# A change to a kernel

A Trainium2 kernel in raw Bass. Each change is traced through the code before it is run; then its result is given, and at the end why.

## The inputs

From the reference program:

~~~python
kernel_name = 'mk_prb_d2_jaxref_r4_862a79'
~~~

The reference program's inputs, by name, type and shape:

~~~text
L0_attn_x: float32 [2, 2048, 256]
L0_attn_Wqa: float32 [256, 64]
L0_attn_Wqb: float32 [64, 256]
L0_attn_Wkva: float32 [256, 32]
L0_attn_Wkvb: float32 [32, 128]
L0_attn_Wout: float32 [256, 256]
L0_attn_bout: float32 [256]
L0_ffn_Wg: float32 [256, 8]
L0_ffn_W_in: float32 [8, 256, 1024]
L0_ffn_W_out: float32 [8, 512, 256]
L1_attn_key_param: float32 [1, 32, 256]
L1_attn_Wq: float32 [256, 256]
L1_attn_bq: float32 [256]
L1_attn_Wk: float32 [256, 256]
L1_attn_bk: float32 [256]
L1_attn_Wv: float32 [256, 256]
L1_attn_bv: float32 [256]
L1_attn_Wo: float32 [256, 256]
L1_attn_bo: float32 [256]
L1_ffn_gate_w: float32 [8, 256]
L1_ffn_lb_bias: float32 [8]
L1_ffn_expert_gate_w: float32 [8, 128, 256]
L1_ffn_expert_up_w: float32 [8, 128, 256]
L1_ffn_expert_down_w: float32 [8, 256, 128]
L1_ffn_shared_gate_w: float32 [256, 256]
L1_ffn_shared_up_w: float32 [256, 256]
L1_ffn_shared_down_w: float32 [256, 256]
~~~

## The kernel

This version passes the check below. Parts that the changes do not touch are left out, as marked.

~~~python
from contextlib import ExitStack
import concourse.bass as bass
from concourse import mybir
F32 = mybir.dt.float32
F32R = mybir.dt.float32r
BF16 = mybir.dt.bfloat16
U32 = mybir.dt.uint32
ALU = mybir.AluOpType
ACT = mybir.ActivationFunctionType
AX = mybir.AxisListType
P = 128
B, S, E = 2, 2048, 256
NT = B * S
TILES = NT // P
EC = E // P
CH = 512
NCH = NT // CH
TPC = CH // P
H, KVH, D = 16, 4, 16
QL, KVL = 64, 32
NX, TOPK, F = 8, 2, 512
CAP = -(-TOPK * NT * 5 // (NX * 4))
SLOTS = NX * CAP
# ... lines 24 to 26 left out
LAT = QL + KVL
COMB = LAT + NX
NEG = -1.0e30
PARTS = 3
VW = 32
RUNS = ((0, 3), (3, 2), (5, 1))
STACK = 6 * D
HP = 2
HPAIRS = B * H // HP
TERMS = ((0, 0), (0, 1), (1, 0))
NQ = S // CH
QT = S // P
HEADS = B * H
def stack(d, q, k, n):
    head, cols = n % (H // HP) * HP, bass.ds(n // (H // HP) * S, S)
    for r, (g, m) in enumerate(RUNS):
        rows = slice(g * D, (g + m) * D)
        for h in range(HP):
            yield q[rows, h], d["q_parts"][0:m, bass.ds(head * D + h * D, D), cols].rearrange("a p n -> a p n")
        yield k[rows, :], d["k_parts"][r:r + 1, bass.ds(head // (H // KVH) * D, D), cols].to_broadcast([m, D, S])
def head_values(d, n):
    return d["v"][bass.ds(n // (H // HP) * NQ, NQ), bass.ds(n % (H // HP) // 2, 1)].rearrange("c o p n -> p (c o) n")
class Steps:
    def __init__(self, eng, sem):
        self.eng, self.sem, self.n = eng, sem, 0
# ... lines 52 to 56 left out
def latents(nc, d, s):
    with ExitStack() as ctx:
        def sb(name, shape, dt=F32):
            return ctx.enter_context(nc.sbuf_tensor(name, shape, dt))
        def pb(name, shape, dt=F32):
            return ctx.enter_context(nc.psum_tensor(name, shape, dt))
        def sem(name):
            return ctx.enter_context(nc.semaphore("lat_" + name))
# ... lines 65 to 73 left out
        cos = sb("cos", [P, S])
        sin = sb("sin", [P, S])
# ... lines 76 to 82 left out
        xn = [sb(f"xn{u}", [P, TPC, E]) for u in range(2)]
        xnT = [sb(f"xnT{u}", [P, EC, CH]) for u in range(2)]
        comb = [sb(f"comb{u}", [COMB, CH]) for u in range(2)]
        by_cos = [sb(f"by_cos{k}", [P, CH]) for k in range(3)]
        by_sin = [sb(f"by_sin{k}", [P, CH]) for k in range(3)]
        rot = [sb(f"rot{k}", [P, CH]) for k in range(3)]
        rest = [sb(f"rest{k}", [P, CH]) for k in range(3)]
        parts = [sb(f"parts{k}", [P, PARTS, CH], BF16) for k in range(3)]
        vtok = [sb(f"vtok{u}", [P, KVH, TPC, VW]) for u in range(2)]
        pT = pb("pT", [P, EC, CH])
        pC = pb("pC", [COMB, CH])
        pR = [pb(f"pR{m}", [P, 2, CH]) for m in range(2)]
# ... lines 95 to 125 left out
        ROUNDS = NCH // 2
        x_rows = d["x"].rearrange("b (c t p) e -> (b c) p t e", t=TPC, p=P)
        xn_rows = d["xn"].rearrange("(c t p) e -> c p t e", t=TPC, p=P)
        def one(ap, c):
            return ap[bass.ds(c, 1)].rearrange("o p t e -> (o p) t e")
        def rounds(eng, chunk):
            with eng.Fori(0, ROUNDS - 2) as j:
                for u in range(2):
                    chunk(2 * j + u, u, 4)
            for c in range(NCH - 4, NCH):
                chunk(c, c % 2, NCH - 1 - c)
        def rows_of(k):
            return P if k < 2 else KVH * D
        block = ctx.enter_context(nc.Block())
        @block.sync
        def _(sp):
# ... lines 142 to 151 left out
            def xn_store(c, u, load):
                sp.wait_ge(xn_ready, 4 * c + 4)
                if load:
                    sp.dma_start(x[u][:], one(x_rows, c + 2)).then_inc(x_in[u], 16)
                sp.dma_start(one(xn_rows, c), xn[u][:]).then_inc(xn_out[u], 16)
            def chunk(c, u, behind):
                if behind >= 2:
                    xn_store(c + 2, u, behind == 4)
                sp.wait_ge(vl_ready, 2 * c + 4)
                sp.dma_start(d["v"][bass.ds(c, 1)].rearrange("o h p n -> p (o h) n"),
                             vtok[u][:].rearrange("p h t n -> p h (t n)")).then_inc(v_out[u], 16)
                for k in range(PAIRS):
                    sp.wait_ge(low_ready, PAIRS * c + k + 1)
# ... lines 165 to 179 stand in the diff
            for u in range(2):
                sp.wait_ge(xn_out[u], 16 * (ROUNDS + 1))
                sp.wait_ge(v_out[u], 16 * (ROUNDS + 1))
            for k in range(PAIRS):
                sp.wait_ge(parts_out[k], 16 * (NCH + 1))
        @block.gpsimd
        def _(pool):
            def turned(c, k):
                pool.wait_ge(pair_used, 2 * (PAIRS * c + k) + 6)
                rows = rows_of(k)
                pool.tensor_tensor(rot[k][0:rows], by_cos[k][0:rows], by_sin[k][0:rows], ALU.add).then_inc(rot_ready, 1)
            def left(c, k):
                pool.wait_ge(high_ready, PAIRS * c + k + 1)
                rows = rows_of(k)
                pool.tensor_tensor(rest[k][0:rows], rot[k][0:rows], parts[k][0:rows, 0],
# ... lines 195 to 203 left out
        def _(act):
# ... lines 205 to 234 left out
            for dst, src in (
# ... lines 236 to 240 left out
            ):
                act.dma_start(dst, src).then_inc(weights_in, 16)
# ... lines 243 to 248 left out
            for dst, src in (
# ... lines 250 to 252 left out
            ):
                act.copy(dst, src).then_inc(swapped, 1)
# ... lines 255 to 259 left out
        def _(pe):
            def turn(c, u):
                pe.wait_ge(xn_ready, 4 * c + 4)
                pe.wait_ge(xnT_ready, 2 * c + 2)
                if not isinstance(c, int) or c:
                    pe.wait_ge(vl_ready, 2 * c)
                for t in range(TPC):
                    for k in range(EC):
                        ins = pe.transpose(pT[:, k, t * P:(t + 1) * P], xn[u][:, t, k * P:(k + 1) * P], ident[:])
# ... lines 269 to 275 left out
            def pair(c, u, k):
                n, m = PAIRS * c + k, (PAIRS * u + k) % 2
                pe.wait_ge(pair_used, 2 * n + 2)
                for a in range(2):
                    w = (wqb, wqb_swap)[a][:, k * P:(k + 1) * P] if k < 2 else (wk, wk_swap)[a][QL:LAT]
                    rows = slice(0, QL) if k < 2 else slice(QL, LAT)
                    ins = pe.matmul(pR[m][0:rows_of(k), a], w, comb[u][rows, :], start=True, stop=True)
# ... lines 283 to 312 left out
        def _(dve):
# ... lines 314 to 324 left out
            def normalise(c, u, x_loads):
# ... lines 326 to 329 left out
                for t in range(TPC):
                    dve.tensor_scalar(xn[u][:, t], x[u][:, t], mean_var[:, t, 0:1], rstd[:, t:t + 1],
                                      ALU.subtract, ALU.mult).then_inc(xn_ready, 1)
            def products(c, u, k):
                n, m = PAIRS * c + k, (PAIRS * u + k) % 2
                rows = rows_of(k)
                at = bass.ds(c % NQ * CH, CH)
                dve.wait_ge(pair_made, n + 1)
                dve.tensor_tensor(by_cos[k][0:rows], pR[m][0:rows, 0], cos[0:rows, at], ALU.mult).then_inc(pair_used, 1)
                dve.tensor_tensor(by_sin[k][0:rows], pR[m][0:rows, 1], sin[0:rows, at], ALU.mult).then_inc(pair_used, 1)
# ... lines 340 to 375 left out
def attention(nc, d, s):
    with ExitStack() as ctx:
        def sb(name, shape, dt=F32):
            return ctx.enter_context(nc.sbuf_tensor("at_" + name, shape, dt))
        def pb(name, shape, dt=F32):
            return ctx.enter_context(nc.psum_tensor("at_" + name, shape, dt))
# ... lines 382 to 396 stand in the diff
        junk = [sb(f"junk{i}", [P, CH], BF16) for i in range(4)]
        piece_max = sb("piece_max", [P, HP, QT, NQ])
        neg_max = sb("neg_max", [P, HP, QT])
        neg_rest = sb("neg_rest", [P, HP, QT])
        max_parts = sb("max_parts", [P, 2, HP, MR, HALF_T], BF16)
        max_rows = [sb(f"max_rows{i}", [HP * MR * HALF_T, P], BF16) for i in range(2)]
        wt = [sb(f"wt{i}", [P, CH]) for i in range(NE_)]
        raw = [sb(f"raw{i}", [P, CH]) for i in range(2)]
        xrow = [[sb(f"xrow{i}{k}", [P, E]) for k in range(2)] for i in range(2)]
        KT = TOPK * TILES
# ... lines 407 to 415 left out
        zeros = scratch(E)
        logits, gates = s["logits"], s["gates"]
        iota, below, ones = scratch(NX), scratch(P), scratch(KT)
# ... lines 419 to 427 left out
        loc, within, drop, slot, slot_low, slot_put, kept = (scratch(KT) for _ in range(7))
        FAR = float(1 << 20)
        pA = [pb(f"A{i}", [P, CH]) for i in range(NA)]
        pB = [pb(f"B{i}", [P, CH]) for i in range(NB)]
        pO = [pb(f"O{i}", [P, CH]) for i in range(2)]
        def pX_of(j):
            return pO[j % 2][:].rearrange("p (t n) -> p t n", t=TPC)
        def pM_of(b):
            return pA[b][0:HP * MR * HALF_T, 0:P // 2].bitcast(BF16)
# ... lines 437 to 443 stand in the diff
        exp_ready = sem("exp_ready")
        counted = sem("counted")
        counted_kept = sem("counted_kept")
        max_in = [sem(f"max_in{i}") for i in range(2)]
        a_made = sem("a_made")
        a_used = sem("a_used")
        max_step = sem("max_step")
        b_made = sem("b_made")
        wt_ready = sem("wt_ready")
        hidden = sem("hidden")
        wt_used = sem("wt_used")
# ... lines 455 to 457 left out
        xrow_in = [sem(f"xrow_in{i}") for i in range(2)]
        put = [sem(f"put{i}") for i in range(2)]
        A = [(i, 512 * m, min(512, P * (i + 1) - 512 * m)) for i in range(QT) for m in range(i // 4 + 1)]
        Bp = [(j, kt, max(0, kt - 4 * j) * P) for j in range(NQ) for kt in range(4 * j + 4)]
        NPC = len(A)
        assert len(Bp) == NPC
        HALF = sum(1 for a in A if a[0] < HALF_T)
        END = [sum(1 for b in Bp if b[0] <= j) for j in range(NQ)]
# ... lines 466 to 469 left out
        COUNT_AT = 12
        SHIFTS, CHOSEN, SLOTS_READY = 67, 71, 90
        BLANKS = SLOTS // P // 8
        PER_A = HP * NPC + 4
        PER_B = HP * NPC
# ... lines 475 to 481 stand in the diff
        def wait(eng, sm, v):
            if not isinstance(v, int) or v > 0:
                eng.wait_ge(sm, v)
        def pB_of(p, h, u):
            return pB[(HP * p + h + 2 * u) % NB]
        block = ctx.enter_context(nc.Block())
# ... lines 488 to 551 stand in the diff
                N = PER_B * n + HP * p + h
                block_ = wt[(HP * p + h) % NE_][:, q0:q0 + P]
                pool.wait_ge(wt_ready, N + 1)
                pool.affine_select(block_, block_, [[1, P]], ALU.is_ge, 0.0, base=0,
                                   channel_multiplier=-1).then_inc(hidden, 1)
            fetch(0)
            fetch(1)
            for n in range(HPAIRS):
                for p in range(NPC):
# ... lines 561 to 572 left out
                    elif n >= 4:
                        if p == END[1]:
                            dispatch(n)
                        if p == END[2] and n + 2 < HPAIRS:
# ... lines 577 to 580 left out
            for i in range(2):
                pool.wait_ge(put[i], 16 * 2 * TOPK * (HPAIRS // 2))
        @block.scalar
        def _(act):
            def raw_copy(n, j):
                G = NQ * n + j
                act.wait_ge(wt_used, PER_B * n + HP * END[j])
                wait(act, oT_made, G - 1)
                act.copy(raw[j % 2][:], pO[j % 2][:]).then_inc(o_ready, 1)
            def round_(n, u, first):
                for p in range(NPC):
                    j, kt, q0 = Bp[p]
                    for h in range(HP):
                        N = PER_B * n + HP * p + h
                        act.wait_ge(b_made, N + 1)
                        wait(act, wt_used, N - NE_ + 1)
                        act.activation(wt[(HP * p + h) % NE_][:, q0:CH], pB_of(p, h, u)[:, q0:CH], ACT.Exp,
                                       scale=D ** -0.5).then_inc(wt_ready, 1)
                    for jj in range(NQ):
                        late = jj == NQ - 1
                        if late and first:
# ... lines 602 to 608 stand in the diff
            round_(0, 0, True)
            act.wait_ge(route_step, SHIFTS)
            act.activation(shifted, shifted, ACT.Exp).then_inc(exp_ready, 1)
            act.activation(top_shift, top_shift, ACT.Exp).then_inc(exp_ready, 1)
            round_(1, 1, False)
            with act.Fori(1, HPAIRS // 2) as j:
                for u in range(2):
                    round_(2 * j + u, u, False)
# ... lines 617 to 631 stand in the diff
                wait(pe, a_used, N - NA + 1)
                pe.transpose(pM_of(b), max_parts[:, half].rearrange("p h a t -> p (h a t)"),
                             identb[:]).then_inc(a_made, 2)
# ... lines 635 to 649 stand in the diff
                if Bp[p4][1] == 0:
                    wait(pe, o_kept, NQ * n + j - 1)
                for p in range(p4, p4 + VG):
                    kt, q0 = Bp[p][1:]
                    for h in range(HP):
                        rows = slice(VW * (2 * h + kt % 2), VW * (2 * h + kt % 2 + 1))
                        late = kt == 1 and q0 > 0
# ... lines 657 to 663 stand in the diff
                G = NQ * n + j
                pe.wait_ge(o_ready, G + 1)
                for t in range(TPC):
                    ins = pe.transpose(pX_of(j)[:, t, :], raw[j % 2][:, t * P:(t + 1) * P], ident[:])
                ins.then_inc(oT_made, 1)
            def counts(n):
                slot = a_slot(COUNT_AT, HP - 1)
# ... lines 671 to 677 stand in the diff
                for p in range(NPC):
                    for h in range(HP):
# ... lines 680 to 686 stand in the diff
                            max_turn(n, 1, PER_A * (n + 1) + M1_SLOT, M1_SLOT % NA)
                        elif h == HP - 1 and p == M1_AT:
                            max_turn(n, 1, PER_A * (n + 1) + NA - 1, 0)
                        if h == HP - 1 and p == M0_AT and ahead:
                            max_turn(n + 1, 0, PER_A * (n + 1) + M0_SLOT, M0_SLOT % NA)
                        piece_b(n, u, p, h)
# ... lines 693 to 717 stand in the diff
            dve.memset(blank[:], 0.0).then_inc(filled, 1)
            dve.memset(piece_max[:], NEG).then_inc(filled, 1)
            dve.tensor_copy(identb[:], ident[:]).then_inc(filled, 1)
            dve.wait_ge(filled, 3)
            dve.wait_ge(consts_in, 16)
            def over_experts(ap):
                return ap.unsqueeze(len(ap.shape)).to_broadcast(list(ap.shape) + [NX])
            def choose(p):
# ... lines 726 to 747 left out
                elif p == 36:
                    dve.tensor_copy(belowb, below).then_inc(filled, 1)
            def place(p):
                if p == COUNT_AT:
                    slot_ = a_slot(COUNT_AT, HP - 1)
                    dve.wait_ge(counted, 2)
                    dve.tensor_copy(tile_before, pA[(slot_ + 1) % NA][:]).then_inc(counted_kept, 1)
                    dve.tensor_copy(tile_count, pA[(slot_ + 2) % NA][:]).then_inc(counted_kept, 1)
# ... lines 756 to 762 stand in the diff
                    dve.wait_ge(route_step, 79)
                    dve.tensor_tensor(run_count, run_count, tile_count, ALU.subtract).then_inc(route_step, 1)
                elif p == 22:
                    dve.wait_ge(route_step, 80)
                    dve.tensor_tensor(tile_before, run_count, tile_before, ALU.add).then_inc(route_step, 1)
# ... lines 768 to 773 left out
                elif p == 25:
# ... lines 775 to 777 left out
                    dve.scalar_tensor_tensor(slot, expert.rearrange("p k t -> p (k t)"), float(CAP), loc,
                                             ALU.mult, ALU.add).then_inc(route_step, 1)
                elif p == 27:
                    dve.wait_ge(route_step, 86)
                    dve.tensor_scalar(slot_low, slot, float(SLOTS - 1), None, ALU.min).then_inc(route_step, 1)
                    dve.tensor_tensor(slot_put, slot, drop, ALU.add).then_inc(route_step, 1)
# ... lines 784 to 814 left out
            def maximum(n, p, h):
                i, k0, w = A[p]
                slot = a_slot(p, h)
                diagonal = k0 + w == P * (i + 1)
                if diagonal:
                    wait(dve, a_used, PER_A * n + slot - 3)
                dve.wait_ge(a_made, PER_A * n + slot + 1)
                top = piece_max[:, h, i, k0 // CH:k0 // CH + 1]
                if diagonal:
                    ins = dve.tensor_tensor_reduce(junk[(HP * i + h) % 4][:, 0:w], pA[slot % NA][:, 0:w], hide[:, CH - w:CH], 1.0, NEG,
                                                   ALU.add, ALU.max, accum_out=top)
                else:
                    ins = dve.tensor_reduce(top, pA[slot % NA][:, 0:w], AX.X, ALU.max)
                ins.then_inc(a_used, 1)
            def max_copy(n, half, N, b):
                dve.wait_ge(a_made, N + 2)
                wait(dve, max_in[half], 32 * n)
                dve.tensor_copy(max_rows[half][:], pM_of(b)).then_inc(a_used, 2)
            def cut_max(n, half, step):
                t = slice(half * HALF_T, (half + 1) * HALF_T)
                base = CUTS * (2 * n + half)
                if step:
                    dve.wait_ge(max_step, base + step)
                if step == 0:
                    dve.wait_ge(a_used, PER_A * n + a_slot((HALF, NPC)[half] - 1, HP - 1) + 1)
                    ins = dve.tensor_reduce(neg_max[:, :, t], piece_max[:, :, t], AX.X, ALU.max, negate=True)
                elif step == 1:
                    ins = dve.tensor_copy(max_parts[:, half, :, 0], neg_max[:, :, t])
                elif step == 2:
                    ins = dve.tensor_tensor(neg_rest[:, :, t], neg_max[:, :, t], max_parts[:, half, :, 0], ALU.subtract)
                elif step == 3:
                    ins = dve.tensor_copy(max_parts[:, half, :, 1], neg_rest[:, :, t])
                else:
                    ins = dve.tensor_tensor(max_parts[:, half, :, 2], neg_rest[:, :, t], max_parts[:, half, :, 1],
                                            ALU.subtract)
                ins.then_inc(max_step, 1)
            def keep(n, j):
                dve.wait_ge(oT_made, NQ * n + j + 1)
                dst = attn[:, n // (H // HP) * QT + j * TPC:n // (H // HP) * QT + (j + 1) * TPC,
                           n % (H // HP) * HP:n % (H // HP) * HP + HP, :]
                src = pX_of(j).rearrange("p t (h a n) -> p t h n a", h=HP, n=VW)[:, :, :, 0:D + 1, :]
                dve.tensor_reduce(dst, src, AX.X, ALU.add).then_inc(o_kept, 1)
            CUT_1 = {k: k for k in range(CUTS)}
            CUT_0 = {HALF + k: k for k in range(CUTS)}
            def round_(n, ahead):
                for p in range(NPC):
                    if ahead:
                        for h in range(HP):
                            maximum(n + 1, p, h)
                    if n == 0:
                        choose(p)
                    elif n == 1:
                        place(p)
                    for jj in range(NQ):
                        late = jj == NQ - 1
                        if p == (END[jj] + LAG + VG) % NPC and not (late and n == 0):
                            keep(n - late, jj)
                    if p in CUT_1:
                        cut_max(n, 1, CUT_1[p])
                    if p == M1_AT and ahead:
                        max_copy(n, 1, PER_A * (n + 1) + M1_SLOT, M1_SLOT % NA)
                    elif p == M1_AT:
                        max_copy(n, 1, PER_A * (n + 1), 0)
                    if ahead and p in CUT_0:
                        cut_max(n + 1, 0, CUT_0[p])
                    if ahead and p == M0_AT:
                        max_copy(n + 1, 0, PER_A * (n + 1) + M0_SLOT, M0_SLOT % NA)
            for p in range(NPC):
                for h in range(HP):
                    maximum(0, p, h)
                if p == M1_AT:
                    dve.wait_ge(a_used, M1_SLOT)
# ... lines 887 to 894 left out
def layer1_weights(nc, d, s):
    with ExitStack() as ctx:
        def sb(name, shape, dt=F32):
            return ctx.enter_context(nc.sbuf_tensor("lw_" + name, shape, dt))
        def pb(name, shape, dt=F32):
            return ctx.enter_context(nc.psum_tensor("lw_" + name, shape, dt))
        def sem(name):
            return ctx.enter_context(nc.semaphore("lw_" + name))
# ... lines 903 to 919 left out
        zeros = sb("zeros", [P, P])
# ... lines 921 to 952 left out
        def _(sp):
# ... lines 954 to 959 left out
            ):
                sp.dma_start(dst, src, allow_slow_non_contiguous=True).then_inc(small_in, 16)
# ... lines 962 to 1038 left out
        def _(pool):
            for g in range(NQ):
                rows = slice(32 * g, 32 * g + NX)
# ... lines 1042 to 1074 left out
            st.did(dve.tensor_tensor(s["values"][:], values4[:].rearrange("p (g n) -> p g n", g=4),
                                     diag_v[:].rearrange("p a n -> p (a n)").unsqueeze(1).to_broadcast([P, 4, 4 * D]),
                                     ALU.mult))
# ... lines 1078 to 1090 left out
def experts(nc, d, s):
    with ExitStack() as ctx:
        def sb(name, shape, dt=F32):
            return ctx.enter_context(nc.sbuf_tensor("ex_" + name, shape, dt))
        def pb(name, shape, dt=F32):
            return ctx.enter_context(nc.psum_tensor("ex_" + name, shape, dt))
        def sem(name):
            return ctx.enter_context(nc.semaphore("ex_" + name))
# ... lines 1099 to 1138 left out
        def wait(eng, sm, v):
            if not isinstance(v, int) or v > 0:
                eng.wait_ge(sm, v)
# ... lines 1142 to 1162 left out
        def _(sp):
# ... lines 1164 to 1167 left out
            def rows(m, i):
                wait(sp, xT_made, m - 1)
                sp.dma_start(x[i][:], one(rows_in, m)).then_inc(x_loaded[i], 16)
            def round_(j, more):
                for i in range(PAIR):
                    m = PAIR * j + i
                    if i < PAIR - 2 or more:
                        rows(m + 2, i % 2)
                    if i % PER == 0 and (i < PER or more):
                        weights(2 * j + i // PER + 1)
# ... lines 1178 to 1184 left out
        def _(pe):
# ... lines 1186 to 1210 left out
            def round_(j, first, last):
                for i in range(PAIR):
                    m, w, b = PAIR * j + i, i // PER, i % 2
                    if i % PER == 0:
                        pe.wait_ge(w_low, CUTS * (2 * j + w) + CUTS_IN)
                    pe.wait_ge(xT_low, m + 1)
                    for f in range(FC):
                        hidden(m, b, w, f)
                        if f == 0 and not (last and i == PAIR - 1):
                            turn(m + 1, 1 - b)
                        if f == 1 and not (first and i == 0):
                            if i % PER == 1:
                                pe.wait_ge(w_low, CUTS * (2 * j + w + 1))
                            output(m - 1, 1 - b, (i - 1) % PAIR // PER)
# ... lines 1225 to 1239 left out
        def _(act):
# ... lines 1241 to 1261 left out
            def round_(j, first, last):
                for i in range(PAIR):
                    m, b = PAIR * j + i, i % 2
                    for f in range(FC):
                        gelus(m, f)
                        if f == 0 and not (last and i == PAIR - 1):
                            xT_copy(m + 1, 1 - b)
                        if f:
                            high(m, b, f - 1)
                        if f == 1 and not (first and i == 0):
                            keep(m - 1, 1 - b)
                        if f == 2 and not (first and i == 0):
                            store(m - 1, 1 - b)
                        if f == 2:
                            cuts(cut, j, i, last)
                    high(m, b, FC - 1)
# ... lines 1278 to 1289 left out
        def _(dve):
# ... lines 1291 to 1297 left out
            def round_(j, first, last):
                for i in range(PAIR):
                    m, b = PAIR * j + i, i % 2
                    for f in range(FC):
                        dve.wait_ge(act_ready, FC * m + f + 1)
                        if f == 0:
                            wait(dve, y_made, m - 1)
                        dve.tensor_tensor(h[b][:, f, :], act_a[f][:], pH[f][:, 1, :], ALU.mult).then_inc(h_ready, 1)
                        if f == 0 and not (last and i == PAIR - 1):
                            xT_rest(m + 1, 1 - b)
                        if f == 2:
                            cuts(cut, j, i, last)
# ... lines 1310 to 1316 left out
def mixing(nc, d, s):
    with ExitStack() as ctx:
        def sb(name, shape, dt=F32):
            return ctx.enter_context(nc.sbuf_tensor("mx_" + name, shape, dt))
        def pb(name, shape, dt=F32):
            return ctx.enter_context(nc.psum_tensor("mx_" + name, shape, dt))
        def sem(name):
            return ctx.enter_context(nc.semaphore("mx_" + name))
# ... lines 1325 to 1344 left out
        xn = [sb(f"xn{u}", [P, 2, E]) for u in range(2)]
        xnT = [sb(f"xnT{u}", [P, EC, 2 * P]) for u in range(2)]
        pA = [pb(f"A{u}", [P, EC, 2 * P]) for u in range(2)]
# ... lines 1348 to 1373 left out
        def wait(eng, sm, v):
            if not isinstance(v, int) or v > 0:
                eng.wait_ge(sm, v)
# ... lines 1377 to 1395 left out
        def _(pool):
            def tile(t, u):
# ... lines 1398 to 1402 left out
                for k in range(TOPK):
                    for w in range(2):
                        pool.indirect_dma_start(
                            out=ye[k][u][:, w, :], out_offset=None, in_=d["expert_out"],
                            in_offset=bass.IndirectOffsetOnAxis(ap=at_slot[u][:, k, w:w + 1], axis=0),
# ... lines 1408 to 1458 left out
        def _(act):
            def turned(t, u):
                act.wait_ge(aT_made, t + 1)
                wait(act, w_made, t - 1)
                act.copy(aT[u][:], pA[u][:]).then_inc(aT_ready, 1)
            def rest(t, u):
# ... lines 1465 to 1471 left out
                dst = d["x1nT"][:, :, bass.ds(t * 2 * P, 2 * P)].rearrange("k p n -> p k n")
                act.dma_start(dst, xnT[u][:]).then_inc(xnT_out[u], 16)
# ... lines 1474 to 1563 left out
def weighting(nc, d, s):
    with ExitStack() as ctx:
        def sb(name, shape, dt=F32):
            return ctx.enter_context(nc.sbuf_tensor("wg_" + name, shape, dt))
        def sem(name):
            return ctx.enter_context(nc.semaphore("wg_" + name))
# ... lines 1570 to 1572 left out
        ones = sb("ones", [P, P])
# ... lines 1574 to 1593 left out
        ones_ready = sem("ones_ready")
# ... lines 1595 to 1600 left out
        after = {}
# ... lines 1602 to 1615 left out
        def _(pool):
            pool.memset(ones[:], 1.0).then_inc(ones_ready, 1)
# ... lines 1618 to 1670 left out
        def _(act):
# ... lines 1672 to 1675 left out
            for t in range(TILES):
                c = t // TPC
                rows = slice(32 * (c % NQ), 32 * (c % NQ) + NX)
# ... lines 1679 to 1686 left out
        def _(pe):
# ... lines 1688 to 1692 left out
            pe.wait_ge(ones_ready, 1)
            pe.wait_ge(dve_step, after["sums"])
            pe.matmul(pS[:], ones[:], sums[:].rearrange("p a e -> p (a e)"), start=True, stop=True).then_inc(summed, 1)
def layer1(nc, d, s):
    with ExitStack() as ctx:
        def sb(name, shape, dt=F32):
            return ctx.enter_context(nc.sbuf_tensor("l1_" + name, shape, dt))
        def pb(name, shape, dt=F32):
            return ctx.enter_context(nc.psum_tensor("l1_" + name, shape, dt))
        def sem(name):
            return ctx.enter_context(nc.semaphore("l1_" + name))
# ... lines 1704 to 1725 left out
        pO = pb("O", [P, E])
# ... lines 1727 to 1769 left out
        def wait(eng, sm, v):
            if v > 0:
                eng.wait_ge(sm, v)
        block = ctx.enter_context(nc.Block())
        @block.sync
        def _(sp):
            sp.dma_start(z[1][:].rearrange("p t n -> p (t n)"), d["c_seg"]).then_inc(consts_in, 16)
            sp.dma_start(inv_k[:], d["c_inv_k"]).then_inc(consts_in, 16)
            def load(c):
                wait(sp, stored[c % 2], 16 * (c // 2))
                sp.dma_start(sumy[c % 2][:], xb_rows[c]).then_inc(base_in[c % 2], 16)
# ... lines 1781 to 1786 left out
            for u in range(2):
                sp.wait_ge(stored[u], 16 * (NCH // 2))
        @block.tensor
        def _(pe):
# ... lines 1791 to 1799 left out
            def turn(c, t):
                if t == 0:
                    pe.wait_ge(over_ready, c + 1)
                    pe.wait_ge(z_ready, TPC * min(NCH, c + 2))
# ... lines 1804 to 1815 left out
            def up(c, i):
# ... lines 1817 to 1827 left out
                if e < NX:
                    rows = slice(32 * (c % NQ), 32 * (c % NQ) + NX)
# ... lines 1830 to 1866 left out
        def _(act):
# ... lines 1868 to 1871 left out
            def mixed(c, t):
                n = TPC * c + t
                act.wait_ge(ao_made, n + 1)
                act.copy(s["mixed"][:, n, :], pO[:]).then_inc(ao_ready, 1)
            def columns(c, k):
                act.wait_ge(s["xT_in"][c // NQ], 16)
                wait(act, z_made, TPC * c)
                cols = xT[:, k, c // NQ * S:(c // NQ + 1) * S].rearrange("p (r j) -> p j r", j=QT)
                act.copy(xT_score[:, k], cols[:, c % NQ * TPC:(c % NQ + 1) * TPC, :]).then_inc(score_cols, 1)
            def high(c):
                act.wait_ge(s["xT_in"][c // NQ], 16)
                wait(act, up_made, MLPS * (c - 1))
                act.copy(xp[c % 2][:, 0], xT[:, :, c * CH:(c + 1) * CH]).then_inc(x_high, 1)
# ... lines 1885 to 1908 left out
        def _(dve):
# ... lines 1910 to 1914 left out
            def sort(c, step):
                k, lower = step // 2, step % 2
                size, dist = STAGES[k]
                src = z[c % 2][:].rearrange("p t n -> p (t n)") if k == 0 else order[(k - 1) % 2][:]
                sv = src.rearrange("p (b n) -> p b n", n=size)
                dv = order[k % 2][:].rearrange("p (b n) -> p b n", n=size)
                half = size // 2
# ... lines 1922 to 1929 left out
                if lower:
                    dve.tensor_tensor(dv[:, :, half:size], high, low_m, ALU.min).then_inc(sort_step, 1)
                else:
                    dve.tensor_tensor(dv[:, :, 0:half], low, high_m, ALU.max).then_inc(sort_step, 1)
# ... lines 1934 to 1961 left out
            def result(c):
                dve.wait_ge(base_in[c % 2], 16 * (c // 2 + 1))
                dve.wait_ge(down_made, MLPS * (c + 1))
                for q in range(PD):
                    rows = sumy[c % 2][:, 2 * q:2 * q + 2, :]
                    dve.tensor_tensor(rows, pD[q][:], rows, ALU.add).then_inc(y_ready, 1)
# ... lines 1968 to 1988 left out
def finish(nc, d, s):
    with ExitStack() as ctx:
        def sb(name, shape, dt=F32):
            return ctx.enter_context(nc.sbuf_tensor("fi_" + name, shape, dt))
        def pb(name, shape, dt=F32):
            return ctx.enter_context(nc.psum_tensor("fi_" + name, shape, dt))
        def sem(name):
            return ctx.enter_context(nc.semaphore("fi_" + name))
# ... lines 1997 to 2003 left out
        pO = [pb(f"O{u}", [P, 2, E]) for u in range(2)]
# ... lines 2005 to 2016 left out
        def wait(eng, sm, v):
            if not isinstance(v, int) or v > 0:
                eng.wait_ge(sm, v)
        def one(ap, t):
            return ap[bass.ds(t, 1)].rearrange("o p w e -> (o p) w e")
        block = ctx.enter_context(nc.Block())
        @block.sync
        def _(sp):
# ... lines 2025 to 2030 left out
            with sp.Fori(1, ROUNDS) as j:
# ... lines 2032 to 2039 left out
        def _(pe):
# ... lines 2041 to 2048 left out
            def project(t, u):
                pe.wait_ge(hT_ready, t + 1)
                wait(pe, res_ready, t - 1)
                for w in range(2):
                    for k in range(EC):
                        ins = pe.matmul(pO[u][:, w, :], hT[u][:, k, w * P:(w + 1) * P], wo[:, k, :],
# ... lines 2055 to 2060 left out
            with pe.Fori(2, ROUNDS) as j:
# ... lines 2062 to 2066 left out
        def _(act):
# ... lines 2068 to 2073 left out
            with act.Fori(1, ROUNDS) as j:
# ... lines 2075 to 2077 left out
        def _(dve):
            def gather(t, u):
                wait(dve, hT_made, t - 1)
                src = s["mixed"][:, bass.ds(2 * t // H * QT, QT), bass.ds(2 * t % H * D, 2 * D)]
                dve.tensor_copy(head[u][:].rearrange("p w (j n) -> p w j n", n=D),
                                src.rearrange("p j (w n) -> p w j n", w=2)).then_inc(head_ready, 1)
            def add(t, u):
# ... lines 2085 to 2087 left out
                dve.tensor_tensor(res[u][:], pO[u][:], part[u][:], ALU.add).then_inc(res_ready, 1)
# ... lines 2089 to 2093 left out
            with dve.Fori(1, ROUNDS - 1) as j:
# ... lines 2095 to 2099 left out
def build(nc, d):
    with ExitStack() as ctx:
        for name, shape, dt in (
            ("xn", [NT, E], F32), ("v", [NCH, KVH, P, TPC * VW], F32),
            ("q_parts", [PARTS, H * D, NT], BF16), ("k_parts", [PARTS, KVH * D, NT], BF16),
            ("buf", [SLOTS, E], F32), ("expert_out", [SLOTS, E], F32),
# ... lines 2106 to 2110 left out
        def keep(name, shape, dt=F32):
            s[name] = ctx.enter_context(nc.sbuf_tensor("s_" + name, shape, dt))
# ... lines 2113 to 2122 left out
        keep("to_scores", [P, EC, H * NPAT])
        keep("score_bias", [P, H * NPAT])
        keep("values", [P, 4, 4 * D])
        keep("neg_rows", [P, NX, P], BF16)
        keep("unsel", [P, NT // NQ], BF16)
        s["unsel_in"] = ctx.enter_context(nc.semaphore("unsel_in"))
# ... lines 2129 to 2140 stand in the diff
        experts(nc, d, s)
        mixing(nc, d, s)
        weighting(nc, d, s)
        keep("mixed", [P, TILES, E])
        layer1(nc, d, s)
        finish(nc, d, s)
# ... lines 2147 to 2155 left out
def constants():
# ... lines 2157 to 2160 left out
    angle = np.outer(np.arange(S, dtype=f), freq).astype(f)[:, at % D // 2].T
    sign = np.where(at % 2 == 0, f(-1), f(1))[:, None]
    hide = np.zeros((P, CH), f)
    hide[:, CH - P:] = np.where(at[None, :] > at[:, None], f(NEG), f(0))
    group = at // VW
# ... lines 2166 to 2178 left out
def kernel(**inputs):
# ... lines 2180 to 2187 left out
    d["out"] = nc.dram_tensor("out_0", (B, S, E), F32, kind="ExternalOutput").ap()
# ... lines 2189 to 2191 left out
~~~

## The check

Each version is built for the chip and then run in the instruction-level simulator with its race detector on. The run must end, and the outputs must be finite and agree with the reference within bounds. A version can fail by a data race, a semaphore race, a deadlock, NaN or inf, wrong values, a read of memory that it has not written, or a refusal by the build. The simulator fills memory that was never written with NaN and refuses most reads of bytes that still belong to an earlier tile. The race detector takes semaphore waits and drains, with what follows from them, as order. Queue order serves between TensorE's matmuls and transposes, except in the row-tile case below; on another engine it does not order a compute instruction's write after an earlier compute instruction's read, whatever the distance. It also counts as data races, when nothing orders them, two engines on one PSUM bank and 32-partition quadrant, reads included; two matmuls from different row tiles of one tiling mode into one bank and quadrant; and two Pool instructions in which different Q7 cores both read or both write the same 16 partitions, the cores being counted from each operand's start partition. A wait on an engine's compute instruction covers its earlier compute instructions. Most reads of SBUF or PSUM bytes last written under another tensor's name are refused, padding included.

## Change 1, to the kernel above

~~~diff
--- before.py
+++ after.py
@@ -165,15 +165,14 @@
                     dst = d["q_parts"][:, k * P:(k + 1) * P] if k < 2 else d["k_parts"]
                     sp.dma_start(dst[:, :, bass.ds(c * CH, CH)].rearrange("a p n -> p a n"),
                                  parts[k][0:rows_of(k)]).then_inc(parts_out[k], 16)
-                if isinstance(c, int) and c == NQ + 1:
-                    first_heads()
-            def first_heads():
+                if isinstance(c, int) and c < NCH - 1:
+                    first_heads(c - NQ)
+            def first_heads(r):
                 for k in range(PAIRS):
                     sp.wait_ge(parts_out[k], 16 * (NQ + 1))
-                for dst, src in stack(d, s["qa"], s["ka"], 0):
-                    sp.dma_start(dst, src).then_inc(s["a_in"][0], 16)
-                for dst, src in stack(d, s["qb"], s["kb"], 0):
-                    sp.dma_start(dst, src).then_inc(s["b_in"][0], 16)
+                for i, (dst, src) in enumerate(stack(d, s["q0"], s["k0"], 0)):
+                    if i // (HP + 1) == r:
+                        sp.dma_start(dst, src).then_inc(s["heads_in"][0], 16)
             for c in range(2):
                 xn_store(c, c, True)
             rounds(sp, chunk)
@@ -382,15 +381,13 @@
         def sem(name):
             return ctx.enter_context(nc.semaphore("at_" + name))
         attn, ident = s["attn"], s["ident"]
-        NA, NB, NE_ = 3, 3, 16
+        NA, NB, NE_ = 3, 3, 20
         MR = PARTS
         HALF_T = QT // 2
         QKS = STACK + MR
-        qa = [s["qa"], sb("qa1", [STACK, HP, S], BF16)]
-        ka = [s["ka"], sb("ka1", [STACK, S], BF16)]
-        qb = [s["qb"], sb("qb1", [QKS, HP, S], BF16)]
-        kb = [s["kb"], sb("kb1", [QKS, S], BF16)]
-        vs = [sb(f"v{u}", [P, NQ, TPC, VW]) for u in range(2)]
+        q = [s["q0"]] + [sb(f"q{i}", [QKS, HP, S], BF16) for i in range(1, 3)]
+        k = [s["k0"]] + [sb(f"k{i}", [QKS, S], BF16) for i in range(1, 3)]
+        vs = [sb(f"v{i}", [P, NQ, TPC, VW]) for i in range(3)]
         identb = sb("identb", [P, P], BF16)
         blank = sb("blank", [P, VW])
         hide = sb("hide", [P, CH])
@@ -437,7 +434,8 @@
         consts_in = sem("consts_in")
         filled = sem("filled")
         ones_ready = sem("ones_ready")
-        a_in, b_in = s["a_in"], s["b_in"]
+        heads_in = s["heads_in"]
+        first_values = sem("first_values")
         routing_in = sem("routing_in")
         buf_blank = sem("buf_blank")
         route_step = sem("route_step")
@@ -475,7 +473,7 @@
         assert PER_A % NA == 0 and PER_B % NE_ == 0
         DIAG = [HP * sum(1 for j, kt, q0 in Bp[:p] if kt >= 4 * j) for p in range(NPC + 1)]
         PER_D = DIAG[NPC]
-        LOADS = (HP + 1) * len(RUNS) * 16
+        LOADS = ((HP + 1) * len(RUNS) + 1) * 16
         def a_slot(p, h):
             return HP * p + h + 2 * (p > M1_AT) + 2 * (p > M0_AT)
         M1_SLOT, M0_SLOT = HP * M1_AT + 2, HP * M0_AT + 4
@@ -488,64 +486,53 @@
         @block.sync
         def _(sp):
             sp.dma_start(hide[:], d["c_hide"]).then_inc(consts_in, 16)
-            def load_a(n, u):
-                wait(sp, a_made, PER_A * (n - 1))
-                for dst, src in stack(d, qa[u], ka[u], n):
-                    sp.dma_start(dst, src).then_inc(a_in[u], 16)
-            def load_b(n, u):
-                wait(sp, wt_used, PER_B * (n - 1))
-                for dst, src in stack(d, qb[u], kb[u], n):
-                    sp.dma_start(dst, src).then_inc(b_in[u], 16)
-                sp.dma_start(vs[u][:].rearrange("p c t n -> p c (t n)"), head_values(d, n)).then_inc(b_in[u], 16)
-            def max_store(n, u, half, copied):
+            def load(n):
+                wait(sp, wt_used, PER_B * (n - 2))
+                for dst, src in stack(d, q[n % 3], k[n % 3], n):
+                    sp.dma_start(dst, src).then_inc(heads_in[n % 3], 16)
+                sp.dma_start(vs[n % 3][:].rearrange("p c t n -> p c (t n)"), head_values(d, n)).then_inc(heads_in[n % 3], 16)
+            def max_store(n, half, copied):
                 sp.wait_ge(a_used, copied)
                 for h in range(HP):
-                    rows = qb[u][STACK:QKS, h, half * S // 2:(half + 1) * S // 2]
+                    rows = q[n % 3][STACK:QKS, h, half * S // 2:(half + 1) * S // 2]
                     sp.dma_start(rows.rearrange("a (t n) -> a t n", n=P),
                                  max_rows[half][h * MR * HALF_T:(h + 1) * MR * HALF_T, :]).then_inc(max_in[half], 16)
-            def round_(n, u):
-                max_store(n, u, 1, PER_A * (n + 1) + M1_SLOT + 2)
-                load_b(n + 1, 1 - u)
-                load_a(n + 2, u)
-                max_store(n + 1, 1 - u, 0, PER_A * (n + 1) + M0_SLOT + 2)
-            sp.dma_start(vs[0][:].rearrange("p c t n -> p c (t n)"), head_values(d, 0)).then_inc(b_in[0], 16)
-            load_a(1, 1)
+            sp.dma_start(vs[0][:].rearrange("p c t n -> p c (t n)"), head_values(d, 0)).then_inc(first_values, 16)
+            load(1)
             sp.dma_start(iota, d["c_iota"]).then_inc(routing_in, 16)
             sp.dma_start(below, d["c_below"]).then_inc(routing_in, 16)
-            max_store(0, 0, 0, M0_SLOT + 2)
-            for n in range(2):
-                round_(n, n)
-            with sp.Fori(1, HPAIRS // 2 - 1) as j:
-                for u in range(2):
-                    round_(2 * j + u, u)
-            max_store(HPAIRS - 2, 0, 1, PER_A * (HPAIRS - 1) + M1_SLOT + 2)
-            load_b(HPAIRS - 1, 1)
-            max_store(HPAIRS - 1, 1, 0, PER_A * (HPAIRS - 1) + M0_SLOT + 2)
-            max_store(HPAIRS - 1, 1, 1, PER_A * HPAIRS + 2)
+            max_store(0, 0, M0_SLOT + 2)
+            for n in range(HPAIRS):
+                last = n == HPAIRS - 1
+                max_store(n, 1, PER_A * HPAIRS + 2 if last else PER_A * (n + 1) + M1_SLOT + 2)
+                if n + 2 < HPAIRS:
+                    load(n + 2)
+                if not last:
+                    max_store(n + 1, 0, PER_A * (n + 1) + M0_SLOT + 2)
         @block.gpsimd
         def _(pool):
-            for u in range(2):
-                pool.memset(kb[u][STACK:QKS], 1.0).then_inc(ones_ready, 1)
+            pool.memset(zeros, 0.0).then_inc(ones_ready, 1)
+            pool.wait_ge(ones_ready, 1)
+            pool.memset(ones, 1.0).then_inc(ones_ready, 1)
             pool.wait_ge(ones_ready, 2)
-            pool.memset(zeros, 0.0).then_inc(ones_ready, 1)
-            pool.wait_ge(ones_ready, 3)
-            pool.memset(ones, 1.0).then_inc(ones_ready, 1)
-            pool.wait_ge(ones_ready, 4)
             pool.memset(onesb, 1.0).then_inc(ones_ready, 1)
-            pool.wait_ge(ones_ready, 5)
+            for i in range(3):
+                pool.wait_ge(ones_ready, 3 + i)
+                pool.memset(k[i][STACK:QKS], 1.0).then_inc(ones_ready, 1)
+            pool.wait_ge(ones_ready, 6)
             def fetch(n):
-                for k in range(2):
-                    t = 2 * n + k
+                for w in range(2):
+                    t = 2 * n + w
                     if n >= 2:
                         pool.wait_ge(put[n % 2], 16 * 2 * TOPK * (n // 2))
-                    pool.dma_start(xrow[n % 2][k][:], d["xn"][t * P:(t + 1) * P]).then_inc(xrow_in[n % 2], 16)
+                    pool.dma_start(xrow[n % 2][w][:], d["xn"][t * P:(t + 1) * P]).then_inc(xrow_in[n % 2], 16)
             def dispatch(n):
                 pool.wait_ge(xrow_in[n % 2], 32 * (n // 2 + 1))
-                for k in range(2):
-                    for c in (2 * n + k, TILES + 2 * n + k):
+                for w in range(2):
+                    for c in (2 * n + w, TILES + 2 * n + w):
                         pool.indirect_dma_start(
                             out=d["buf"], out_offset=bass.IndirectOffsetOnAxis(ap=s["slot_put"][:, c:c + 1], axis=0),
-                            in_=xrow[n % 2][k][:], in_offset=None, bounds_check=SLOTS - 1, oob_is_err=False,
+                            in_=xrow[n % 2][w][:], in_offset=None, bounds_check=SLOTS - 1, oob_is_err=False,
                         ).then_inc(put[n % 2], 16)
             def causal(n, p, h):
                 j, kt, q0 = Bp[p]
@@ -602,7 +589,7 @@
                             continue
                         if p == (END[jj] + LAG) % NPC:
                             raw_copy(n - late, jj)
-            act.wait_ge(ones_ready, 3)
+            act.wait_ge(ones_ready, 1)
             blanks = d["buf"].rearrange("(a p r) e -> a p r e", p=P, r=8)
             for a in range(BLANKS):
                 act.dma_start(blanks[a], zeros.unsqueeze(1).to_broadcast([P, 8, E])).then_inc(buf_blank, 16)
@@ -617,15 +604,13 @@
             raw_copy(HPAIRS - 1, NQ - 1)
         @block.tensor
         def _(pe):
-            pe.wait_ge(filled, 3)
-            pe.wait_ge(ones_ready, 2)
-            def piece_a(n, u, p, h):
+            def piece_a(n, p, h):
                 i, k0, w = A[p]
                 slot = a_slot(p, h)
                 if p == 0 and h == 0:
-                    pe.wait_ge(a_in[u], LOADS * (n // 2 + 1))
+                    pe.wait_ge(heads_in[n % 3], LOADS * (n // 3 + 1) - 16 * (n % 3 == 0))
                 wait(pe, a_used, PER_A * n + slot - NA + 1)
-                pe.matmul(pA[slot % NA][:, 0:w], qa[u][:, h, i * P:(i + 1) * P], ka[u][:, k0:k0 + w],
+                pe.matmul(pA[slot % NA][:, 0:w], q[n % 3][0:STACK, h, i * P:(i + 1) * P], k[n % 3][0:STACK, k0:k0 + w],
                           start=True, stop=True).then_inc(a_made, 1)
             def max_turn(n, half, N, b):
                 pe.wait_ge(max_step, CUTS * (2 * n + half) + CUTS)
@@ -635,15 +620,14 @@
             def piece_b(n, u, p, h):
                 j, kt, q0 = Bp[p]
                 if p == 0 and h == 0:
-                    pe.wait_ge(b_in[u], (LOADS + 16) * (n // 2 + 1))
                     pe.wait_ge(max_in[0], 32 * (n + 1))
                 if p == END[1] and h == 0:
                     pe.wait_ge(max_in[1], 32 * (n + 1))
                 again = 2 * (u == 0 and p == 0 and h == 0)
                 wait(pe, wt_ready, PER_B * n + HP * p + h - NB + 1 + again)
-                pe.matmul(pB_of(p, h, u)[:, q0:CH], kb[u][:, kt * P:(kt + 1) * P],
-                          qb[u][:, h, j * CH + q0:(j + 1) * CH], start=True, stop=True).then_inc(b_made, 1)
-            def values(n, u, p4):
+                pe.matmul(pB_of(p, h, u)[:, q0:CH], k[n % 3][:, kt * P:(kt + 1) * P],
+                          q[n % 3][:, h, j * CH + q0:(j + 1) * CH], start=True, stop=True).then_inc(b_made, 1)
+            def values(n, p4):
                 pe.wait_ge(wt_ready, PER_B * n + HP * (p4 + VG))
                 wait(pe, hidden, PER_D * n + DIAG[p4 + VG])
                 j = Bp[p4][0]
@@ -657,7 +641,7 @@
                         if late:
                             pe.matmul(pO[j % 2][rows, 0:q0], blank[:], wt[(HP * p4 + h) % NE_][:, 0:q0],
                                       start=True, stop=False)
-                        pe.matmul(pO[j % 2][rows, q0:CH], vs[u][:, kt // TPC, kt % TPC, :],
+                        pe.matmul(pO[j % 2][rows, q0:CH], vs[n % 3][:, kt // TPC, kt % TPC, :],
                                   wt[(HP * p + h) % NE_][:, q0:CH], start=kt < 2 and not late,
                                   stop=kt >= 4 * j + 2).then_inc(wt_used, 1)
             def turn(n, j):
@@ -671,7 +655,7 @@
                 pe.wait_ge(a_used, PER_A * (n + 1) + slot + 1)
                 pe.wait_ge(route_step, CHOSEN)
                 pe.wait_ge(filled, 4)
-                pe.wait_ge(ones_ready, 5)
+                pe.wait_ge(ones_ready, 3)
                 pe.matmul(pA[(slot + 1) % NA][:], belowb, chosen, start=True, stop=True).then_inc(counted, 1)
                 pe.matmul(pA[(slot + 2) % NA][:], onesb, chosen, start=True, stop=True).then_inc(counted, 1)
             def round_(n, u, first, ahead):
@@ -680,7 +664,7 @@
                         if n == 1 and p == COUNT_AT + 1 and h == 0:
                             pe.wait_ge(counted_kept, 2)
                         if ahead:
-                            piece_a(n + 1, 1 - u, p, h)
+                            piece_a(n + 1, p, h)
                         if n == 1 and p == COUNT_AT and h == HP - 1:
                             counts(n)
                         if h == HP - 1 and p == M1_AT and ahead:
@@ -693,25 +677,28 @@
                     p4 = p - LAG - VG + 1
                     if p4 % VG == 0:
                         if p4 >= 0:
-                            values(n, u, p4)
+                            values(n, p4)
                         elif not first:
-                            values(n - 1, 1 - u, NPC + p4)
+                            values(n - 1, NPC + p4)
                     for j in range(NQ):
                         late = j == NQ - 1
                         if p == (END[j] + LAG + VG - 1) % NPC and not (late and first):
                             turn(n - late, j)
             for p in range(NPC):
                 for h in range(HP):
-                    piece_a(0, 0, p, h)
+                    piece_a(0, p, h)
                 if p == M1_AT:
                     pe.wait_ge(a_made, M1_SLOT)
                     pe.sem_inc(a_made, 2)
                 if p == M0_AT:
+                    pe.wait_ge(filled, 3)
+                    pe.wait_ge(ones_ready, 6)
+                    pe.wait_ge(first_values, 16)
                     max_turn(0, 0, M0_SLOT, M0_SLOT % NA)
             for n in range(HPAIRS):
                 round_(n, n % 2, n == 0, n + 1 < HPAIRS)
             for p4 in range(NPC - LAG // VG * VG - VG, NPC, VG):
-                values(HPAIRS - 1, 1, p4)
+                values(HPAIRS - 1, p4)
             turn(HPAIRS - 1, NQ - 1)
         @block.vector
         def _(dve):
@@ -756,7 +743,7 @@
                 elif COUNT_AT < p <= COUNT_AT + NX:
                     e = p - COUNT_AT - 1
                     dve.wait_ge(counted_kept, 2)
-                    dve.wait_ge(ones_ready, 5)
+                    dve.wait_ge(ones_ready, 3)
                     dve.tensor_tensor_scan(by_expert(run_count)[:, :, e], ones, by_expert(tile_count)[:, :, e],
                                            0.0, ALU.mult, ALU.add).then_inc(route_step, 1)
                 elif p == 21:
@@ -2129,12 +2116,10 @@
         s["xT_in"] = [ctx.enter_context(nc.semaphore(f"xT_in{b}")) for b in range(B)]
         with ExitStack() as heads:
             for name, shape, dt in (
-                ("qa", [STACK, HP, S], BF16), ("ka", [STACK, S], BF16),
-                ("qb", [STACK + PARTS, HP, S], BF16), ("kb", [STACK + PARTS, S], BF16),
+                ("q0", [STACK + PARTS, HP, S], BF16), ("k0", [STACK + PARTS, S], BF16),
             ):
                 s[name] = heads.enter_context(nc.sbuf_tensor("s_" + name, shape, dt))
-            for name in ("a_in", "b_in"):
-                s[name] = [heads.enter_context(nc.semaphore(f"{name}{u}")) for u in range(2)]
+            s["heads_in"] = [heads.enter_context(nc.semaphore(f"heads_in{i}")) for i in range(3)]
             latents(nc, d, s)
             attention(nc, d, s)
         layer1_weights(nc, d, s)
~~~

### Trace

1. The hunks in order.
   - Latents, sync: `first_heads` runs at c = 4, 5, 6, one run of `stack` each, into `s["q0"]`, `s["k0"]` on `heads_in[0]`.
   - Attention buffers: `NE_` goes from 16 to 20. The pairs qa/ka and qb/kb become three `q`, `k` of 99 rows, and `vs` gets three buffers.
   - Semaphores: `a_in`/`b_in` become `heads_in[3]`, and `first_values` is new. `LOADS` is now (9+1)*16 = 160.
   - Sync: one `load(n)`, with the Fori unrolled.
   - Pool: memsets reordered, and k renamed w in the helpers.
   - Act, PE and DVE: `ones_ready` thresholds change, PE's opening waits move to `M0_AT`, operands use n % 3.
   - build: allocation of `q0`, `k0`, `heads_in`.

2. `first_heads` trips. `rounds` gives integer c only for 4, 5, 6, 7, and `c < NCH - 1` keeps 4, 5, 6, so r = 0, 1, 2. `stack` yields two q rows and one k row per run, so `i // (HP + 1)` is 0,0,0,1,1,1,2,2,2. All nine copies go out once, adding 144 to `heads_in[0]`. Rows are 0:48, 48:80, 80:96, inside 99.

3. Can c = 4 read q_parts too early, now that it runs a chunk sooner? Pair 0 needs columns 0:2048, which are chunks 0..3. `sp.wait_ge(parts_out[k], 16 * (NQ + 1))` asks 80, and the closing `16 * (NCH + 1)` after eight stores shows one extra 16. Taken as an initial credit, 80 means four stores landed.
   - Chunk 4's store is already issued at that wait. Could its increments help reach 80? `parts[k]` is one buffer per k. Chunk 4's store follows `low_ready`, which means the buffer was rewritten after store 3 drained. The writers' waits are left out, but the single buffer needs that order in the passing version too.
   - Chunks 4 to 7 write columns from 2048 on, which pair 0 does not read.

4. `heads_in` counts. For n = 0 PE waits 160 - 16 = 144, matching step 2. For n = 3 it waits 320 - 16 = 304 = 144 + 160. For n = 15 it waits 6*160 - 16 = 944 = 144 + 5*160. For n = 1 it is 160 and for n = 14, 14//3+1 = 5 gives 800; each matches.
   - Could loads n and n+3 overlap on one semaphore? `load(n+3)` waits `wt_used` at PER_B*(n+1), which PE reaches after `piece_a(n)` waited. They cannot.

5. Buffer reuse. `load(n + 2)` overwrites buffer (n-1)%3 after `wt_used >= PER_B*n` (PER_B = 80). That value means every `values` matmul of pair n-1 has completed, and those follow all of its `piece_a` and `piece_b` on PE. So q, k and vs are free.
   - At n = 0, `load(2)` waits on 0, skipped, into a fresh buffer. At n = 13, `load(15)` waits 1040, the end of pair 12, which held buffer 0.
   - The rows 96:99 written by `max_store(n+1, 0, ...)` come on SP after `load(n+1)`'s wait for pair n-2, which used the same buffer. `piece_b(n-2)` is therefore done.
   - While these rows are stored, `piece_a` reads `[0:STACK]`, rows 0..95, so the partitions are disjoint.

6. Do the new reads see written bytes? `piece_b` reads 99 rows of both. k rows 96:99 come from the Pool memsets, q rows 96:99 from `max_store` under `max_in`, and rows 0:96 under `heads_in` waited a round earlier. Row starts 0 and 96 are those the old kernel used, and K = 96 and 99 are unchanged. vs[0] has its own `first_values`, waited at `M0_AT` before any `values`; vs of other pairs is inside 160.

7. Pool memsets. zeros makes 1, ones 2, onesb 3, then k0, k1, k2 make 4, 5, 6, each behind a wait for the previous one. The core clash between a start at partition 0 and a start at 96 is covered by `pool.wait_ge(ones_ready, 3 + i)`, and later Pool work by the wait for 6. Act needs zeros (1), `counts` needs onesb (3), DVE needs ones (2, asks 3), and PE asks 6 before `piece_b(0)`. All agree. DMA into k rows 0:96 is disjoint from rows 96:99.

8. PE's moved waits. Until `M0_AT` PE issues only `piece_a(0)` and a `sem_inc` at `M1_AT`; neither uses identb, blank or the ones rows. `max_turn(0, 0, ...)` is the first use of identb and follows `pe.wait_ge(filled, 3)`. DVE posts those at its start, before depending on PE, and SP issues the vs[0] copy early, so no cycle forms.

9. `NE_` = 20: 80 % 20 = 0, so slots continue across rounds. Act waits `N - NE_ + 1`, matching one `wt_used` per slot in (p, h) order.
   - The blank matmul at kt = 1 reads slot HP*p4+h after that slot was counted used. Could Act overwrite it? The next write needs `b_made` for the piece ten p later, formerly eight. PE issues `values(n, p4)` in the turn p4+LAG+VG-1; LAG and VG are not shown, but the margin only widens. p4 there has kt = 0 and q0 = 0, so columns 0:q0 are written.

10. Deadlock through SP's single order. Iteration n waits for `a_used` at the M1 slot of round n, then `wt_used` PER_B*n (the tail of n-1, issued early in round n), then the M0 slot. None depends on something SP issues later: round n's `piece_a(n+1)` uses `load(n+1)` from iteration n-1, and `load(1)` is issued before the loop. At n = 14 no load is issued and `max_store(15, 0, ...)` follows; at n = 15 `PER_A*HPAIRS + 2` is kept.

11. Space in bytes per partition: heads 49152 to 36864, vs 4096 to 6144, wt 32768 to 40960, a net fall of 2048. Latents holds 12288 less. Semaphores: four become three, plus `first_values`.

12. Names: does the list `k` get shadowed? The loops in `fetch` and `dispatch` now use w, comprehensions have their own scope, and `piece_a`, `piece_b` and `load` assign no k or q. Lines left out cannot be judged.

13. Weighing: no fault found. The riskiest access is the three-way reuse of q and k by `load(n + 2)` and the row stores after it, closed by `wait(sp, wt_used, PER_B * (n - 2))`. The next is the earlier `first_heads`, closed by the wait for 80. The forecast is a pass, with some doubt from the hidden lines.

Verdict before the run: it passes the check (chance of passing: 86 in 100).

### Result

The version passed the check. It also gave the right result on a Trainium2 chip.

## Why change 1 passed

A near version failed with a semaphore race:

~~~text
SemaphoreRace: SP (I-1217) increments semaphore 103:heads_in0 from 144 to 160 and is not ordered after PE (I-4229)'s wait for it >= 144, which can be met by SP (I-196) (incremented it to 16), SP (I-197) (incremented it to 32), SP (I-198) (incremented it to 48), SP (I-212) (incremented it to 64), SP (I-213) (incremented it to 80), SP (I-214) (incremented it to 96), SP (I-226) (incremented it to 112), SP (I-227) (incremented it to 128), SP (I-228) (incremented it to 144) and also by SP (I-197) (incremented it to 32), SP (I-198) (incremented it to 48), SP (I-212) (incremented it to 64), SP (I-213) (incremented it to 80), SP (I-214) (incremented it to 96), SP (I-226) (incremented it to 112), SP  [cut]
~~~

From that version to this one:

~~~diff
--- before.py
+++ after.py
@@ -436,4 +436,5 @@
         ones_ready = sem("ones_ready")
         heads_in = s["heads_in"]
+        first_values = sem("first_values")
         routing_in = sem("routing_in")
         buf_blank = sem("buf_blank")
@@ -486,11 +487,9 @@
         def _(sp):
             sp.dma_start(hide[:], d["c_hide"]).then_inc(consts_in, 16)
-            def load_values(n):
-                sp.dma_start(vs[n % 3][:].rearrange("p c t n -> p c (t n)"), head_values(d, n)).then_inc(heads_in[n % 3], 16)
             def load(n):
                 wait(sp, wt_used, PER_B * (n - 2))
                 for dst, src in stack(d, q[n % 3], k[n % 3], n):
                     sp.dma_start(dst, src).then_inc(heads_in[n % 3], 16)
-                load_values(n)
+                sp.dma_start(vs[n % 3][:].rearrange("p c t n -> p c (t n)"), head_values(d, n)).then_inc(heads_in[n % 3], 16)
             def max_store(n, half, copied):
                 sp.wait_ge(a_used, copied)
@@ -499,5 +498,5 @@
                     sp.dma_start(rows.rearrange("a (t n) -> a t n", n=P),
                                  max_rows[half][h * MR * HALF_T:(h + 1) * MR * HALF_T, :]).then_inc(max_in[half], 16)
-            load_values(0)
+            sp.dma_start(vs[0][:].rearrange("p c t n -> p c (t n)"), head_values(d, 0)).then_inc(first_values, 16)
             load(1)
             sp.dma_start(iota, d["c_iota"]).then_inc(routing_in, 16)
@@ -610,5 +609,5 @@
                 slot = a_slot(p, h)
                 if p == 0 and h == 0:
-                    pe.wait_ge(heads_in[n % 3], LOADS * (n // 3 + 1) - 16 * (n == 0))
+                    pe.wait_ge(heads_in[n % 3], LOADS * (n // 3 + 1) - 16 * (n % 3 == 0))
                 wait(pe, a_used, PER_A * n + slot - NA + 1)
                 pe.matmul(pA[slot % NA][:, 0:w], q[n % 3][0:STACK, h, i * P:(i + 1) * P], k[n % 3][0:STACK, k0:k0 + w],
@@ -695,5 +694,5 @@
                     pe.wait_ge(filled, 3)
                     pe.wait_ge(ones_ready, 6)
-                    pe.wait_ge(heads_in[0], LOADS)
+                    pe.wait_ge(first_values, 16)
                     max_turn(0, 0, M0_SLOT, M0_SLOT % NA)
             for n in range(HPAIRS):
~~~

Pair 0's heads share `heads_in[0]` with later loads, and PE must wait below the full `LOADS` = 160, because `first_heads` gives only nine copies, 9 × 16 = 144. That holds only if every other increment of the semaphore is ordered after PE's wait or after those nine.

The near version also put `load_values(0)` on `heads_in[0]` and still waited for 144 at n = 0. The message names I-1217, from 144 to 160, as not ordered after PE I-4229's wait, and lists nine SP increments that can reach 144. Those nine stand in three groups of three, as `first_heads` issues them. I-1217 is the values copy, the tenth, since the next increments of `heads_in[0]`, those of `load(3)`, are held back by `wt_used`. Any nine of the ten can make 144, so the wait could pass with one head copy still missing.

The DMA page states the same hazard: two DMAs in flight on one semaphore can let a wait pass before the earlier data has landed.

Here `head_values(d, 0)` goes to `first_values`, with `pe.wait_ge(first_values, 16)` before `max_turn(0, 0, ...)` and all `values` calls. The wait for 144 therefore needs all nine copies. Later n with n % 3 == 0 lack those 16 for good, hence `- 16 * (n % 3 == 0)`: 304 for n = 3, 944 for n = 15. `load(3)` adds to the semaphore only after `wt_used` reaches 80, which follows PE's wait for 144.

The trace in hindsight. The forecast was right. Steps 4 and 6 decided it: 144 + 160k counted against every later wait, no overlap of loads n and n+3, and `first_values` apart. The trace did not spell out that a tenth increment could stand in for a missing head copy.

Step 3 took the extra 16 on `parts_out` as an initial credit and left the writers' waits to unprinted lines. It closed partly on what the passing version needs. Step 9 rested on `LAG` and `VG`, which are not shown. The pass supports both readings in the simulator, and the run on the chip gave the right result.

To carry over. When several copies share one semaphore, check that every increment a wait does not count is ordered after that wait or after the increments it counts. A copy not needed until later, such as the first values here, wants its own semaphore if the earlier wait does not count it and it is ordered after neither.
